# A change to a kernel

A Trainium2 kernel in raw Bass. Each change is traced through the code before it is run; then its result is given, and at the end why.

## The inputs

The reference program's inputs, by name, type and shape:

~~~text
x: float32 [4, 1024, 256]
ctx_1024: float32 [4, 64, 256]
fside_BxSxS2_0: float32 [4, 1024, 64]
mask_BxSxS2_ik1: int32 [4, 1024, 64]
L0_xattn_Wi0: float32 [1024, 512]
L0_xattn_Wh0: float32 [1024, 256]
L0_xattn_bi0: float32 [1024]
L0_xattn_bh0: float32 [1024]
L0_xattn_Wi1: float32 [1024, 256]
L0_xattn_Wh1: float32 [1024, 256]
L0_xattn_bi1: float32 [1024]
L0_xattn_bh1: float32 [1024]
L0_xattn_Wq: float32 [256, 256]
L0_xattn_Wo: float32 [256, 512]
L0_xattn_bo: float32 [256]
L0_ffn_W_in: float32 [256, 1024]
L0_ffn_b_in: float32 [1024]
L0_ffn_W_out: float32 [1024, 256]
L0_ffn_b_out: float32 [256]
L1_xattn_wq_k: float32 [256, 256]
L1_xattn_wq_b: float32 [256]
L1_xattn_wk_k: float32 [256, 256]
L1_xattn_wk_b: float32 [256]
L1_xattn_wv_k: float32 [256, 256]
L1_xattn_wv_b: float32 [256]
L1_xattn_wo_k: float32 [256, 256]
L1_xattn_wo_b: float32 [256]
L1_ffn_switch_w: float32 [256, 8]
L1_ffn_switch_b: float32 [8]
L1_ffn_w1: float32 [8, 256, 1024]
L1_ffn_b1: float32 [8, 1024]
L1_ffn_w2: float32 [8, 1024, 256]
L1_ffn_b2: float32 [8, 256]
~~~

## The kernel

This version passes the check below. Parts that the changes do not touch are left out, as marked.

~~~python
import math
import numpy as np
import concourse.bass as bass
from concourse import mybir
from concourse.alu_op_type import AluOpType as ALU
from contextlib import ExitStack
F32 = mybir.dt.float32
BF16 = mybir.dt.bfloat16
I32 = mybir.dt.int32
ACT = mybir.ActivationFunctionType
AX = mybir.AxisListType
B, T, D, S = 4, 1024, 256, 64
FF = 1024
E = 8
H, DH = 16, 16
P = 128
NT = B * T // P
# ... lines 18 to 25 left out
GATES = 4
# ... lines 27 to 37 left out
class Pool:
    def __init__(self, nc, ctx, stage, arena=None):
        self.nc, self.ctx, self.stage, self.arena = nc, ctx, stage, arena
    def sbuf(self, name, shape, dt=F32):
        if self.arena is not None:
            return self.arena.take(shape)
        return self.ctx.enter_context(self.nc.sbuf_tensor(f"{self.stage}_{name}", shape, dt))
    def psum(self, name, shape=(P, 512), dt=F32):
        return self.ctx.enter_context(self.nc.psum_tensor(f"{self.stage}_{name}", list(shape), dt))
    def sem(self, name):
        taken = self.nc.alloc_semaphore(f"{self.stage}_{name}")
        TAKEN.append(taken)
        return taken
# ... lines 51 to 59 left out
def norm_memory(pool):
# ... lines 61 to 63 left out
    m.update({f"{n}_done": pool.sem(f"norm_{n}_done") for n in ("eps", "stats", "mean_var", "std", "rstd")})
# ... lines 65 to 76 left out
def norm_scalar(nc, act, m, n, s):
    act.wait_ge(m["mean_var_done"], n)
    nc.scalar.activation(m["std"][s][:], m["mean_var"][s][:, 1:2], ACT.Sqrt, bias=m["eps"][:]).then_inc(m["std_done"], 1)
# ... lines 80 to 89 left out
def front(nc, ins, x_staged, xT_all, w):
    with ExitStack() as ctx:
# ... lines 92 to 97 left out
        bias = [m.sbuf(f"bias{i}", [P, 2, GATES, 64]) for i in range(2)]
        bo = m.sbuf("bo", [P, D])
        kp = [m.psum(f"kp{k}") for k in range(2)]
        vp = [m.psum(f"vp{k}") for k in range(2)]
        turned = [m.psum(f"turned{i}") for i in range(2)]
        zeroed, ident_done = m.sem("zeroed"), m.sem("ident_done")
        x_in = [m.sem(f"x_in{g}") for g in range(NB)]
        fold_in, scan_in, bias_in = m.sem("fold_in"), m.sem("scan_in"), m.sem("bias_in")
        folded, scaled, halved = m.sem("folded"), m.sem("scaled"), m.sem("halved")
        xn_done, turned_done, xT_done = (m.sem(n) for n in ("xn_done", "turned_done", "xT_done"))
        tile_at = lambda n: x_staged[:, n // B, n % B, :]
        with nc.Block() as block:
            @block.sync
            def _(sp):
# ... lines 112 to 118 left out
                for l in range(2):
                    for tile, name in ((bias[0], f"bi{l}"), (bias[1], f"bh{l}")):
# ... lines 121 to 136 left out
            def _(pe):
                def fold():
                    pe.wait_ge(fold_in, 64)
                    for k in range(2):
                        for c in range(KC):
                            nc.tensor.matmul(kp[k][:, 0:B * S], wq[:, c, k, :], w["ctxT"][:, c, :],
                                             start=c == 0, stop=c == KC - 1)
                        for c in range(KC):
                            last = nc.tensor.matmul(vp[k][:, 0:D], ctx_split[:, c, k, :], womt[:, c, :],
                                                    start=c == 0, stop=c == KC - 1)
                    last.then_inc(folded, 1)
                pe.wait_ge(ident_done, 1)
                for n in range(NT):
                    pe.wait_ge(xn_done, n + 1)
                    if n >= 2:
                        pe.wait_ge(xT_done, n - 1)
                    for c in range(KC):
                        last = nc.tensor.transpose(turned[n % 2][:, P * c:P * c + P], xn[n % 2][:, P * c:P * c + P], w["ident"][:])
                    last.then_inc(turned_done, 1)
                    if n == 2 * B:
                        fold()
            @block.scalar
            def _(act):
                act.wait_ge(norm["eps_done"], 1)
                for n in range(NT + 1):
                    if n < NT:
                        norm_scalar(nc, act, norm, n + 1, n % 2)
                    if n > 0:
                        act.wait_ge(turned_done, n)
                        nc.scalar.activation(xT_all[:, :, P * (n - 1):P * n],
                                             turned[(n - 1) % 2][:, 0:D].rearrange("p (c n) -> p c n", c=KC), ACT.Copy).then_inc(xT_done, 1)
                act.wait_ge(scan_in, 6 * 16)
                for name in ("wh0", "wi1", "wh1"):
                    gates = w[name][:].rearrange("p k j (g u) -> p (k j) g u", g=GATES)
                    nc.scalar.activation(gates[:, :, 0:2, :], gates[:, :, 0:2, :], ACT.Copy, scale=0.25).then_inc(halved, 1)
                    nc.scalar.activation(gates[:, :, 2, :], gates[:, :, 2, :], ACT.Copy, scale=0.5).then_inc(halved, 1)
                    nc.scalar.activation(gates[:, :, 3, :], gates[:, :, 3, :], ACT.Copy, scale=0.25).then_inc(halved, 1)
                act.wait_ge(halved, 9)
            @block.vector
            def _(dve):
                nc.vector.memset(norm["eps"][:], EPS).then_inc(norm["eps_done"], 1)
                for n in range(NT + 1):
                    if n < NT:
                        if n % B == 0:
                            dve.wait_ge(x_in[n // B], 16)
                        norm_moments(nc, dve, norm, n + 1, n % 2, tile_at(n))
                    if n > 0:
                        if n > 2:
                            dve.wait_ge(turned_done, n - 2)
                        norm_apply(nc, dve, norm, n, (n - 1) % 2, tile_at(n - 1), xn[(n - 1) % 2][:]).then_inc(xn_done, 1)
                dve.wait_ge(bias_in, 16 * 5)
                nc.vector.tensor_tensor(bias[0][:], bias[0][:], bias[1][:], ALU.add).then_inc(scaled, 1)
                dve.wait_ge(scaled, 1)
                for at, gates in ((0, slice(0, 1)), (2, slice(3, 4))):
                    nc.vector.tensor_scalar(w["bias"][:, :, at:at + 1, :], bias[0][:, :, gates, :], 0.5, None, ALU.mult).then_inc(scaled, 1)
                nc.vector.scalar_tensor_tensor(w["bias"][:, :, 1, :], bias[0][:, :, 1, :], 0.5, bias[0][:, :, 2, :],
                                               ALU.mult, ALU.add).then_inc(scaled, 1)
                dve.wait_ge(folded, 1)
                for k in range(2):
                    nc.vector.tensor_scalar(w["kp"][:, k, :, :].rearrange("p b s -> p (b s)"), kp[k][:, 0:B * S], 0.5,
                                            None, ALU.mult).then_inc(scaled, 1)
                    nc.vector.tensor_tensor(w["vp"][:, k, :, :].rearrange("p j u -> p (j u)"), vp[k][:, 0:D], bo[:],
                                            ALU.add).then_inc(scaled, 1)
                dve.wait_ge(scan_in, 6 * 16)
                for name in ("wx", "wa"):
                    halve_sigmoid_gates(nc, w[name][:].rearrange("p k j (g u) -> p (k j) g u", g=GATES), 1.0, scaled)
                nc.vector.tensor_scalar(w["woh"][:], w["woh"][:], 0.5, None, ALU.mult).then_inc(scaled, 1)
                dve.wait_ge(scaled, 13)
def scan(nc, ins, xT_all, a_hist, xres, ffn, w_out_scratch, slots_x, a_rows, w):
    U = 2
    with ExitStack() as ctx:
        m = Pool(nc, ctx, "scan")
        F, IG, O = range(3)
        GATE_F, GATE_I, GATE_G, GATE_O = range(GATES)
        BANK = (F, IG, IG, O)
        ROWS = (B, 2 * B, 2 * B, B)
        FIRST = (B, B, 0, B)
        HALVED = (GATE_O,)
        layer_sums = [m.psum(f"sums{l}", (P, 3, 512)) for l in range(2)]
        sums = [[t[:, g, :] for g in range(3)] for t in layer_sums]
        scores, a_sum = m.psum("scores"), m.psum("a_sum")
        turned = [[sums[l][g][:, 128:192] for g in range(3)] for l in range(2)]
        gates_of = [[turned[l][g].rearrange("p (k u) -> p k u", k=2) for g in range(3)] for l in range(2)]
        halved_of = lambda l, g: turned[l][g][:, 0:2 * B].rearrange("p (k b) -> p k b", k=2)
        a_sumT = a_sum[:, 128:160]
        mixed, spread_total = scores[:, 192:224], a_sum[:, 256:257]
        scanned = [m.sbuf(f"scanned{l}", [P, 2, 2, B, 3]) for l in range(2)]
        flat = [t[:].rearrange("p f k b e -> p f (k b e)") for t in scanned]
        cell = [sums[l][F][:, 256:280] for l in range(2)]
        tanh_c = [sums[l][O][:, 288:296] for l in range(2)]
        twice_c = [t.rearrange("p (v e) -> p v e", e=3)[:, :, 2] for t in cell]
        input_term = [t[:, 1].rearrange("p k b e -> p (k b) e")[:, :, 2] for t in scanned]
        f_factor = [t[:, 0, :, :, 1] for t in scanned]
        c_factor = [t[:, 0].rearrange("p k b e -> p (k b) e")[:, :, 2] for t in scanned]
        tanh_ig = [m.sbuf(f"tanh_ig{l}", [P, 2, 2, B]) for l in range(2)]
        tanh_o = [m.sbuf(f"tanh_o{l}", [P, 2, B]) for l in range(2)]
        hT = [m.sbuf(f"hT{l}", [P, 2, 3 * B]) for l in range(2)]
        aT = m.sbuf("aT", [P, 2, 3 * B])
        xT = m.sbuf("xT", [P, 2, 3 * B])
        zeros = m.sbuf("zeros", [P, 64])
        state_of = lambda tile: tile[:, :, B:2 * B]
        exps, expsT = m.sbuf("exps", [P, S]), m.sbuf("expsT", [P, B + 2 * 32])
        exps_at = [[expsT[:, 32 * k + B * (1 - half):32 * k + B * (1 - half) + 2 * B] for half in range(2)] for k in range(2)]
        from_h, a_natural = m.sbuf("from_h", [P, 32]), m.sbuf("a_natural", [P, 32])
        neg_max, total, inv = m.sbuf("neg_max", [P, 1]), m.sbuf("total", [P, 1]), m.sbuf("inv", [P, 1])
        own_rows = m.sbuf("own_rows", [P, 2 * B])
        gates_summed = [[m.sem(f"summed_{g}{l}") for g in ("f", "ig", "o")] for l in range(2)]
        gates_turned = [[m.sem(f"turned_{g}{l}") for g in ("f", "ig", "o")] for l in range(2)]
        ig_tanh, c_terms, c_done, c_kept, h_factors, h_ready = ([m.sem(f"{n}{l}") for l in range(2)]
                                                               for n in ("ig_tanh", "c_terms", "c_done", "c_kept", "h_factors", "h_ready"))
        (a_ready, x_ready, scores_done, max_done, exps_done, exps_turned, h_summed, h_kept, total_spread, a_terms, a_scaled, a_turned,
# ... lines 248 to 254 stand in the diff
        amax, scale = m.sbuf("amax", [P, 2, FC]), m.sbuf("scale", [P, 2, FC])
        back = ffn["back"]
        raw = ffn["raw"]
        raw_in, ranged, scaled, rounded, restored = (m.sem(n) for n in ("raw_in", "ranged", "scaled", "rounded", "restored"))
        seeded = [m.sem(f"seeded{l}") for l in range(2)]
        part = m.sbuf("part", [P, B, 2, P])
        stage = m.sbuf("stage", [P, B, 2, P])
        mid = m.sbuf("mid", [P, B, D])
        stats, moments = m.sbuf("stats", [P, B, 6]), m.sbuf("moments", [P, B, 2])
        held = m.sbuf("held", [P, 2])
        part_done, staged, rows_out, mid_in, folded, spread_done, moments_done, moments_kept = (m.sem(n) for n in (
            "part_done", "staged", "rows_out", "mid_in", "folded", "spread_done", "moments_done", "moments_kept"))
        with nc.Block() as block:
            @block.gpsimd
            def _(pool):
                nc.gpsimd.sem_inc(staged, 2 * B)
                with pool.Fori(1, NB) as g:
                    for b in range(B):
                        for k in range(2):
                            pool.wait_ge(a_kept, g * P)
                            pool.wait_ge(staged, 2 * B * g)
                            nc.gpsimd.tensor_copy(part[:, b, k, :], a_hist[:, bass.ds(g * P - P, P), k, b]).then_inc(part_done, 1)
            @block.sync
            def _(sp):
                for at, name in enumerate(("w_in", "w_out")):
                    sp.dma_start(raw[:, at, :, :], ins[name]).then_inc(raw_in, 16)
                for b in range(B):
                    sp.dma_start(xres[:, :, b, :], ins["x"][b].rearrange("(g p) d -> p g d", p=P)).then_inc(ffn["x_in"], 16)
                sp.dma_start(ffn["b_in"][:], ins["b_in"]).then_inc(ffn["x_in"], 16)
                sp.wait_ge(blank_made, 1)
                for n in range(SLOT_TILES):
                    sp.dma_start(slots_x[P * n:P * n + P, :], blank[:]).then_inc(blanked, 16)
                sp.wait_ge(blanked, 16 * SLOT_TILES)
                sp.wait_ge(restored, FC)
                sp.dma_start(w_out_scratch, raw[:, 1, :, :]).then_inc(ffn["w_out_kept"], 16)
                sp.wait_ge(ffn["w_out_kept"], 16)
                for g in range(1, NB):
                    sp.wait_ge(staged, 2 * B * g + 2 * B)
                    for b in range(B):
                        rows = a_rows[b, bass.ds(g * P - P, P), :].rearrange("(q r) (j k u) -> j r k q u", q=4, j=4, k=2)
                        for j in range(4):
                            for k in range(2):
                                sp.dma_start(rows[j][:, k], stage[32 * j:32 * j + 32, b, k, :].rearrange("p (q u) -> p q u", q=4)).then_inc(rows_out, 16)
                    sp.wait_ge(rows_out, ROWS_OUT * g + ROWS_OUT)
                    sp.wait_ge(folded, B * g)
                    sp.dma_start(mid[:], a_rows[:, bass.ds(g * P - P, P), :].rearrange("b p d -> p b d")).then_inc(mid_in, 16)
            @block.tensor
            def _(pe):
                def product(layer, state, weight, gates=(GATE_I, GATE_G, GATE_F, GATE_O), done=None):
                    for g in gates:
                        packed = g in HALVED
                        for half in range(2 if packed else 1):
                            first, rows = (B * (1 - half), 2 * B) if packed else (FIRST[g], ROWS[g])
                            width = 32 if packed else 64
                            for k in range(2):
                                for j in range(4):
                                    last = nc.tensor.matmul(sums[layer][BANK[g]][32 * j:32 * j + rows, 0:width],
                                                            state[:, k, first:first + rows],
                                                            weight[:, k, j, 64 * g + 32 * half:64 * g + 32 * half + width], start=False,
                                                            stop=done is not None and g != GATE_I and k == 1 and (half == 1 or not packed),
                                                            skip_group_check=True)
                        if done is not None and g != GATE_I:
                            last.then_inc(done[BANK[g]], 1)
                    return last
                def head_product(bank, state, weight):
                    for k in range(2):
                        for j in range(4):
# ... lines 322 to 330 stand in the diff
                    return last
                def step(t, last=False):
                    n = t + 1
                    pe.wait_ge(a_ready, n)
                    product(0, aT, w["wa"], done=gates_summed[0])
                    pe.wait_ge(seeded[1], n)
                    product(1, hT[1], w["wh1"])
                    pe.wait_ge(h_ready[0], n + 1)
                    product(1, hT[0], w["wi1"], done=gates_summed[1])
                    if not last:
                        pe.wait_ge(seeded[0], n + 1)
                        product(0, hT[0], w["wh0"], (GATE_F, GATE_I, GATE_G))
                    pe.wait_ge(h_ready[1], n + 1)
                    head_product(scores, state_of(hT[1]), w["kp"]).then_inc(scores_done, 1)
                    halves_product(a_sum, lambda k, half: hT[1][:, k, B * (1 - half):B * (1 - half) + 2 * B], w["woh"]).then_inc(h_summed, 1)
                    if not last:
                        product(0, hT[0], w["wh0"], (GATE_O,))
# ... lines 348 to 360 stand in the diff
                for l in range(2):
                    for bank in sums[l]:
                        last = nc.tensor.matmul(bank[:, 0:64], w["ident"][:], zeros[:], start=True, stop=True, skip_group_check=True)
                    last.then_inc(opened, 1)
                pe.wait_ge(seeded[0], 1)
                pe.wait_ge(x_ready, 1)
                product(0, xT, w["wx"]).then_inc(x_used, 1)
                with pe.Fori(0, T - 1) as t:
                    step(t)
                step(T - 1, last=True)
            @block.scalar
            def _(act):
                def take_x(t):
                    nc.scalar.activation(state_of(xT), xT_all[:, :, bass.ds(t * B, B)], ACT.Copy).then_inc(x_ready, 1)
                def seed(l, n):
                    act.wait_ge(h_ready[l], n)
                    nc.scalar.activation(layer_sums[l][:, :, 0:64], w["bias"][:, l, :, :], ACT.Copy).then_inc(seeded[l], 1)
                def step(n):
                    for l in range(2):
                        act.wait_ge(gates_turned[l][IG], n)
                        nc.scalar.activation(tanh_ig[l][:], gates_of[l][IG][:, :, 0:2 * B].rearrange("p k (f b) -> p f k b", f=2),
                                             ACT.Tanh).then_inc(ig_tanh[l], 1)
                        act.wait_ge(gates_turned[l][F], n)
                        nc.scalar.activation(f_factor[l], gates_of[l][F][:, :, 0:B], ACT.Tanh).then_inc(c_terms[l], 1)
                        act.wait_ge(gates_turned[l][O], n)
                        nc.scalar.activation(tanh_o[l][:], halved_of(l, O), ACT.Tanh).then_inc(h_factors[l], 1)
                        act.wait_ge(c_done[l], n)
                        nc.scalar.activation(tanh_c[l], twice_c[l], ACT.Tanh, scale=0.5).then_inc(h_factors[l], 1)
# ... lines 389 to 396 stand in the diff
                act.wait_ge(opened, 2)
                for l in range(2):
                    seed(l, 1)
                take_x(0)
                act.wait_ge(x_used, 1)
                take_x(1)
                step(1)
                with act.Fori(0, T // U - 1) as i:
                    t = i * U
                    for s in range(U):
                        make_a(t + s + 1)
                        act.wait_ge(x_used, t + s + 2)
                        take_x(t + s + 2)
                        step(t + s + 2)
                make_a(T - 1)
                step(T)
                make_a(T)
            @block.vector
            def _(dve):
                nc.vector.sem_inc(rows_out, ROWS_OUT)
                nc.vector.sem_inc(folded, B)
                for l in range(2):
                    for bank in sums[l]:
                        nc.vector.memset(bank[:, 0:192], 0.0)
                    nc.vector.memset(scanned[l][:, 0].rearrange("p k b e -> p (k b e)"), 0.0)
                    nc.vector.memset(scanned[l][:, 1, :, :, 0:2].rearrange("p k b e -> p (k b) e"), 1.0)
                    nc.vector.memset(hT[l][:], 0.0).then_inc(h_ready[l], 1)
                nc.vector.memset(blank[:, 0:D], 0.0)
                nc.vector.memset(blank[:, D:ROW], NOBODY).then_inc(blank_made, 1)
                nc.vector.memset(xT[:], 0.0)
                nc.vector.memset(zeros[:], 0.0)
                nc.vector.memset(scores[:, 0:S], 0.0)
                nc.vector.memset(a_sum[:, 0:S], 0.0)
                nc.vector.memset(expsT[:, 0:B], 0.0)
                for half in range(2):
                    nc.vector.tensor_copy(own_rows[:, B * half:B * half + B], w["ident"][:, 0:100:33])
                nc.vector.tensor_copy(scores[:, S:S + 1], w["off_rows"][:])
                nc.vector.memset(aT[:], 0.0).then_inc(a_ready, 1)
                dve.wait_ge(a_ready, 1)
                nc.vector.memset(mixed, 0.0)
                nc.vector.memset(spread_total, 1.0).then_inc(zeroed, 1)
                def turn(l, g, n):
                    dve.wait_ge(gates_summed[l][g], n)
                    width = 32 if g == O else 64
                    nc.vector.transpose(turned[l][g][:, 0:width], sums[l][g][:, 0:width]).then_inc(gates_turned[l][g], 1)
                def largest(at, f):
                    nc.vector.tensor_reduce(amax[:, at, f:f + 1], raw[:, at, f, :], AX.X, ALU.max, apply_absolute_value=True).then_inc(ranged, 1)
                def find_scales(gap):
                    if gap == 0:
                        dve.wait_ge(ranged, 2 * FC)
                        nc.vector.tensor_scalar(amax[:], amax[:], 1e-8, None, ALU.max).then_inc(ranged, 1)
                    if gap == 1:
                        dve.wait_ge(ranged, 2 * FC + 1)
                        nc.vector.reciprocal(scale[:], amax[:]).then_inc(ranged, 1)
                    if gap == 2:
                        nc.vector.tensor_scalar(back[:], amax[:], 1.0 / 127.0, None, ALU.mult).then_inc(ranged, 1)
                        dve.wait_ge(ranged, 2 * FC + 2)
                        nc.vector.tensor_scalar(scale[:], scale[:], 127.0, None, ALU.mult).then_inc(ranged, 1)
                def scale_weight(at, f):
                    dve.wait_ge(ranged, 2 * FC + 4)
                    nc.vector.tensor_scalar(raw[:, at, f, :], raw[:, at, f, :], scale[:, at, f:f + 1], 127.0, ALU.mult, ALU.min).then_inc(scaled, 1)
                def round_weight(at, f):
                    dve.wait_ge(scaled, 2 * f + at + 1)
                    nc.vector.tensor_scalar(raw[:, at, f, :], raw[:, at, f, :], ROUND, ROUND, ALU.add, ALU.subtract).then_inc(rounded, 1)
                def restore_weight(f):
                    dve.wait_ge(rounded, 2 * f + 2)
                    nc.vector.tensor_scalar(raw[:, 1, f, :], raw[:, 1, f, :], back[:, 1, f:f + 1], None, ALU.mult).then_inc(restored, 1)
                def range_step(f):
                    return lambda gap: largest(gap, f) if gap < 2 else None
                def scale_step(f):
                    return lambda gap: scale_weight(gap, f) if gap < 2 else None
                def round_step(f):
                    return lambda gap: round_weight(gap, f) if gap < 2 else restore_weight(f)
                def turn_part(g, b, k):
                    dve.wait_ge(part_done, 2 * B * g)
                    dve.wait_ge(rows_out, ROWS_OUT * g)
                    nc.vector.transpose(stage[:, b, k, :], part[:, b, k, :]).then_inc(staged, 1)
                def fold(g, b):
                    x = tile_of(xres, g - 1, b)
                    dve.wait_ge(mid_in, 16 * g)
                    nc.vector.tensor_tensor(x, mid[:, b, :], x, ALU.add).then_inc(folded, 1)
                def spread(g, b):
                    dve.wait_ge(folded, B * g + B)
                    nc.vector.memset(held[:, 0:1], 0.0)
                    nc.vector.bn_stats(stats[:, b, :], tile_of(xres, g - 1, b)).then_inc(spread_done, 1)
# ... lines 482 to 489 left out
                def late(g, at):
                    def between(gap):
# ... lines 492 to 497 left out
                        elif 9 <= at < 11:
                            spread(g, 2 * (at - 9) + gap)
# ... lines 500 to 504 left out
                def step(t, s, between=lambda gap: None):
# ... lines 506 to 521 left out
                    nc.vector.tensor_reduce(neg_max[:], scores[:, 0:S + 1], AX.X, ALU.max, negate=True).then_inc(max_done, 1)
                    dve.wait_ge(h_summed, n)
                    nc.vector.tensor_scalar(from_h[:], a_sum[:, 0:32], 1.0, None, ALU.mult).then_inc(h_kept, 1)
                    dve.wait_ge(exps_done, n)
                    nc.vector.transpose(expsT[:, B:], exps[:]).then_inc(exps_turned, 1)
                    dve.wait_ge(total_spread, n)
                    nc.vector.reciprocal(inv[:], spread_total).then_inc(a_terms, 1)
                    dve.wait_ge(a_terms, 2 * n)
                    nc.vector.scalar_tensor_tensor(a_natural[:], mixed, inv[:], from_h[:], ALU.mult, ALU.add).then_inc(a_scaled, 1)
# ... lines 531 to 562 left out
def add_attention_and_normalize(nc, raw, a_hist, xres, xn, norm_max, w):
    with ExitStack() as ctx:
# ... lines 565 to 573 left out
        weight_done, weight_kept, eps_done, std_done, rstd_done, shift_done = (m.sem(n) for n in (
            "weight_done", "weight_kept", "eps_done", "std_done", "rstd_done", "shift_done"))
        turned_done, sum_done, stats_done, moments_done, xn_done, row_max_done, max_done, all_done = (m.sem(n) for n in (
            "turned_done", "sum_done", "stats_done", "moments_done", "xn_done", "row_max_done", "max_done", "all_done"))
        LAST = NB - 1
        parts = (slice(0, LAST), slice(LAST, NB))
        with nc.Block() as block:
# ... lines 581 to 598 left out
            def _(act):
# ... lines 600 to 603 left out
                def deviations(part):
                    nc.scalar.activation(std[:, parts[part], :], moments[:, parts[part], :, 1], ACT.Sqrt, bias=eps[:]).then_inc(std_done, 1)
                def normalize(n):
                    g, b = n // B, n % B
                    nc.scalar.activation(xn[:, g, b, :], xres[:, g, b, :], ACT.Identity, bias=shift[:, g, b:b + 1],
# ... lines 609 to 626 left out
            def _(dve):
                nc.vector.memset(eps[:], EPS).then_inc(eps_done, 1)
                def add(b):
                    dve.wait_ge(turned_done, b + 1)
                    for k in range(2):
                        half = xres[:, LAST, b, :].rearrange("p (j k r) -> p j k r", j=4, k=2)[:, :, k, :]
                        last = nc.vector.tensor_tensor(half, turned[b][:, P * k:P * k + P].rearrange("p (j r) -> p j r", j=4), half, ALU.add)
                    last.then_inc(sum_done, 1)
                def spread(b):
                    dve.wait_ge(sum_done, b + 1)
                    nc.vector.bn_stats(stats[:, b, :], xres[:, LAST, b, :]).then_inc(stats_done, 1)
# ... lines 638 to 655 left out
                for b in range(B):
                    spread(b)
# ... lines 658 to 674 left out
def ffn_hidden(nc, ins, xn, norm_max, hidden, hidden_max, w_out_scratch, w):
    with ExitStack() as ctx:
# ... lines 677 to 685 left out
        step, scaled_done, xq_done, turned_done, high_done, low_done, sum_done, gelu_done, row_max_done, max_done, all_done = (
            m.sem(n) for n in ("step", "scaled_done", "xq_done", "turned_done", "high_done", "low_done", "sum_done",
                               "gelu_done", "row_max_done", "max_done", "all_done"))
        with nc.Block() as block:
# ... lines 690 to 722 left out
            def _(act):
# ... lines 724 to 730 left out
                def gelus(i, t):
                    g = 2 * i + t // B
                    for f in range(2 * (t % B), 2 * (t % B) + 2):
                        act.wait_ge(sum_done, FC * g + f + 1 + 2 * FC)
                        nc.scalar.activation(hidden[:, f, bass.ds(g * 4 * P, 4 * P)], summed[f % 4][:], ACT.Gelu,
                                             bias=w["b_in"][:, f:f + 1], scale=back_in[:, f:f + 1]).then_inc(gelu_done, 1)
# ... lines 737 to 774 left out
def output_and_queries(nc, ins, hidden, hidden_max, xres, q_all, w, h, arena):
    with ExitStack() as ctx:
# ... lines 777 to 784 left out
        kT = room.sbuf("kT", [P, KC, B * S])
        twice = room.sbuf("twice", [P, KC, B, 2, S])
        v = room.sbuf("v", [P, B, D])
        mask_int = room.sbuf("mask_int", [P, NB, B, S]).bitcast(I32)
# ... lines 789 to 793 left out
        step, scaled_done, hq_done, sum_done, bias_done, out_done = (
            m.sem(n) for n in ("step", "scaled_done", "hq_done", "sum_done", "bias_done", "out_done"))
        xn_done, turned_done, xT_done, q_sum_done, q_done = (
            m.sem(n) for n in ("xn_done", "turned_done", "xT_done", "q_sum_done", "q_done"))
        loaded, masks_in, masks, k_done, v_done, kT_done, doubled, built = (
            m.sem(n) for n in ("loaded", "masks_in", "masks", "k_done", "v_done", "kT_done", "doubled", "built"))
# ... lines 800 to 803 left out
        with nc.Block() as block:
# ... lines 805 to 815 left out
            def _(pool):
# ... lines 817 to 824 left out
                for at, (mask, width, count) in enumerate(((head_mask, DH, 8), (pair_mask, S, 2))):
# ... lines 826 to 832 left out
            def _(pe):
# ... lines 834 to 863 left out
                for c in range(KC):
                    for k in range(KC):
                        last = nc.tensor.matmul(k_sum[c][:, 0:B * S], h["wk"][:, k, P * c:P * c + P], h["ctxT"][:, k, :],
# ... lines 867 to 877 left out
            def _(act):
# ... lines 879 to 888 left out
                def keep_queries(i, t):
                    if t % B < B - 1:
                        return
                    for c in range(KC):
                        act.wait_ge(q_sum_done, KC * (2 * i + t // B) + c + 1 + 2 * KC)
                        nc.scalar.activation(q_all[:, c, bass.ds((2 * i + t // B) * B * P, B * P)], q_sum[c][:], ACT.Identity,
                                             bias=h["bq"][:, c:c + 1], scale=DH ** -0.5).then_inc(q_done, 1)
                in_steps(act, [(deviation, 2), (keep, 5), (keep_queries, 7)], NB // 2, 2 * B)
                for c in range(KC):
                    act.wait_ge(k_done, c + 1)
                    nc.scalar.activation(kT[:, c, :], k_sum[c][:, 0:B * S], ACT.Identity, bias=bk[:, c:c + 1]).then_inc(kT_done, 1)
            @block.vector
            def _(dve):
# ... lines 902 to 930 left out
                for c in range(KC):
                    dve.wait_ge(kT_done, c + 1)
                    for b in range(B):
                        nc.vector.tensor_tensor(h["keys"][:, c, b, :, :],
                                                kT[:, c, S * b:S * b + S].unsqueeze(1).broadcast_to([P, 8, S]),
                                                head_mask[:].unsqueeze(2).broadcast_to([P, 8, S]), ALU.mult).then_inc(built, 1)
# ... lines 937 to 947 left out
def attention(nc, xres, q_all, w, arena):
    with ExitStack() as ctx:
        m = Pool(nc, ctx, "attn", arena)
        q = [m.sbuf(f"q{i}", [P, KC, P]) for i in range(2)]
        probs = [m.sbuf(f"probs{i}", [P, H, S]) for i in range(2)]
        weighted = [m.sbuf(f"weighted{i}", [P, H, S]) for i in range(2)]
# ... lines 954 to 956 left out
        neg_high, total, inv = (([m.sbuf(f"{n}{i}", [P, H]) for i in range(2)]) for n in ("neg_high", "total", "inv"))
        scores = [m.psum(f"scores{i}", (P, KC, 512)) for i in range(2)]
        heads_of = [t[:].rearrange("p c (h s) -> p (c h) s", s=S) for t in scores]
        turned = [m.psum(f"turned{i}") for i in range(2)]
        mixed, y = m.psum("mixed"), m.psum("y")
        lone_done = m.sem("lone_done")
        (q_ready, scores_done, added, high_done, shifted, exp_done, total_done, inv_done, grouped, weighted_done,
         turned_done, pT_done, mixed_done, mixedT_done, y_done, bias_done, out_done) = (m.sem(n) for n in (
             "q_ready", "scores_done", "added", "high_done", "shifted", "exp_done", "total_done", "inv_done", "grouped",
             "weighted_done", "turned_done", "pT_done", "mixed_done", "mixedT_done", "y_done", "bias_done", "out_done"))
        number = lambda g, b: B * g + b + 1
        with nc.Block() as block:
            @block.tensor
            def _(pe):
# ... lines 971 to 975 left out
                def score(g, b):
                    pe.wait_ge(q_ready, number(g, b))
                    pe.wait_ge(lone_done, LONE * number(g, b))
                    for c in range(KC):
                        last = nc.tensor.matmul(scores[b % 2][:, c, :], q[b % 2][:, c, :], w["keys"][:, c, b, :, :].rearrange("p h s -> p (h s)"),
                                                start=True, stop=True)
                    last.then_inc(scores_done, 1)
                def turn(g, b):
                    n = number(g, b)
                    pe.wait_ge(weighted_done, n + 2)
                    for half in range(2):
                        pe.wait_ge(pT_done, 2 * n + half - 1)
                        for c in range(4):
                            heads = slice(8 * half + 2 * c, 8 * half + 2 * c + 2)
                            last = nc.tensor.transpose(turned[half][:, P * c:P * c + P],
                                                       weighted[b % 2][:, heads, :].rearrange("p h s -> p (h s)"), w["ident"][:])
                        last.then_inc(turned_done, 1)
                def mix(g, b):
# ... lines 994 to 996 left out
                    for c in range(8):
                        rows = slice(32 * (c % 4), 32 * (c % 4) + 32)
                        last = nc.tensor.matmul(mixed[rows, P * (c // 4):P * (c // 4) + P], w["values"][:, b, 32 * c:32 * c + 32],
# ... lines 1000 to 1010 left out
            def _(act):
# ... lines 1012 to 1017 left out
                def lone_exps(g, b):
                    act.wait_ge(shifted, number(g, b) + 2)
                    for h in range(LONE):
                        nc.scalar.activation(probs[b % 2][:, h, :], heads_of[b % 2][:, h, :], ACT.Exp, bias=neg_high[b % 2][:, h:h + 1],
                                             accum_out=total[b % 2][:, h:h + 1]).then_inc(lone_done, 1)
                def exps(g, b):
                    nc.scalar.activation(probs[b % 2][:, LONE:H, :], probs[b % 2][:, LONE:H, :], ACT.Exp).then_inc(exp_done, 1)
                def keep_turned(g, b):
                    n = number(g, b)
                    act.wait_ge(mixed_done, n)
                    for half in range(2):
                        act.wait_ge(turned_done, 2 * n + 3 + half)
                        nc.scalar.activation(pT[:, 4 * half:4 * half + 4, :].rearrange("p c n -> p (c n)"), turned[half][:],
                                             ACT.Copy).then_inc(pT_done, 1)
                def keep_mixed(g, b):
                    act.wait_ge(mixed_done, number(g, b) + 1)
                    nc.scalar.activation(mixedT[b % 2][:].rearrange("p c n -> p (c n)"), mixed[:, 0:D], ACT.Copy).then_inc(mixedT_done, 1)
                in_steps(act, [(fetch, 0), (keep_turned, 3), (lone_exps, 1), (keep_mixed, 3), (exps, 1)])
            @block.vector
            def _(dve):
                nc.vector.sem_inc(grouped, 2)
                nc.vector.sem_inc(weighted_done, 2)
                def shift(g, b):
# ... lines 1041 to 1043 left out
                    nc.vector.tensor_tensor(heads_of[s], heads_of[s], tile_of(w["neg"], g, b).unsqueeze(1).broadcast_to([P, H, S]),
# ... lines 1045 to 1049 left out
                    nc.vector.tensor_tensor(probs[s][:, LONE:H, :], heads_of[s][:, LONE:H, :],
                                            neg_high[s][:, LONE:H].unsqueeze(2).broadcast_to([P, H - LONE, S]), ALU.add).then_inc(shifted, 1)
                def sums(g, b):
                    n = number(g, b)
                    dve.wait_ge(exp_done, n)
                    nc.vector.tensor_reduce(total[b % 2][:, LONE:H], probs[b % 2][:, LONE:H, :], AX.X, ALU.add).then_inc(total_done, 1)
                    dve.wait_ge(weighted_done, n)
                    dve.wait_ge(total_done, n)
                    nc.vector.reciprocal(inv[b % 2][:], total[b % 2][:]).then_inc(inv_done, 1)
# ... lines 1059 to 1065 left out
            def _(pool):
                nc.gpsimd.sem_inc(turned_done, 4)
                def weigh(g, b):
# ... lines 1069 to 1074 left out
                    nc.gpsimd.tensor_tensor(weighted[s][:], probs[s][:],
                                            tile_of(w["group_prob"], g, b).unsqueeze(1).broadcast_to([P, H, S]), ALU.mult).then_inc(grouped, 1)
                    pool.wait_ge(grouped, n + 2)
                    pool.wait_ge(inv_done, n)
                    nc.gpsimd.tensor_tensor(weighted[s][:], weighted[s][:], inv[s][:].unsqueeze(2).broadcast_to([P, H, S]),
                                            ALU.mult).then_inc(weighted_done, 1)
                in_steps(pool, [(weigh, 2)])
def route(nc, ins, xres, rows, slot, expert, slots_x, x_rows, w):
    with ExitStack() as ctx:
# ... lines 1084 to 1088 left out
        before, ones = m.sbuf("before", [P, P]), m.sbuf("ones", [P, P])
        down, tile_no = m.sbuf("down", [P, E]), m.sbuf("tile_no", [P, SLOT_TILES])
        number_int = m.sbuf("number_int", [P, SLOT_TILES], I32)
        logits, exps, picked = (m.sbuf(n, [P, NT, E]) for n in ("logits", "exps", "picked"))
        one_hot, upto = m.sbuf("one_hot", [P, NT, E]), m.sbuf("upto", [P, NT, E])
        top, total, pick = (m.sbuf(n, [P, NT]) for n in ("top", "total", "pick"))
# ... lines 1095 to 1102 left out
        loaded, const, xn_done, turned_done, xT_done, sum_done, logits_done, step, exp_done, counted = (
            m.sem(n) for n in ("loaded", "const", "xn_done", "turned_done", "xT_done", "sum_done", "logits_done", "step",
                               "exp_done", "counted"))
        xn_kept = m.sem("xn_kept")
        tokens_kept = m.sem("tokens_kept")
        with nc.Block() as block:
# ... lines 1109 to 1157 left out
            def _(act):
# ... lines 1159 to 1174 left out
                nc.scalar.activation(exps[:], logits[:], ACT.Exp).then_inc(exp_done, 1)
            @block.vector
            def _(dve):
# ... lines 1178 to 1207 left out
                then(nc.vector.tensor_reduce(total[:], exps[:], AX.X, ALU.add), 7)
                then(nc.vector.reciprocal(rows[:, :, D + 1], total[:]), 8)
                dve.wait_ge(counted, 1)
                then(nc.vector.tensor_copy(picked[:].rearrange("p n e -> p (n e)"), count[:, 0:NT * E]), 9)
                nc.vector.memset(exps[:], 1.0).then_inc(step, 1)
                dve.wait_ge(step, 10)
                for e in range(E):
                    nc.vector.tensor_tensor_scan(upto[:, :, e], exps[:, :, e], picked[:, :, e], 0.0, ALU.mult, ALU.add).then_inc(step, 1)
# ... lines 1216 to 1219 left out
                then(nc.vector.tensor_tensor_scan(tile_end[:], exps[:, 0, :], tiles[:], 0.0, ALU.mult, ALU.add), k + 3)
# ... lines 1221 to 1233 left out
def scatter(nc, ins, rows, slot, slots_x, w):
    sent = Pool(nc, None, "scatter").sem("sent")
# ... lines 1236 to 1246 left out
def experts(nc, ins, expert, slots_x, x_rows, out_rows, w):
    with ExitStack() as ctx:
# ... lines 1249 to 1251 left out
        before = [m.sbuf(f"before{i}", [P, D]) for i in range(2)]
        xT = m.sbuf("xT", [P, KC, P])
        bias = [m.sbuf(f"bias{i}", [P, FF + D]) for i in range(B)]
# ... lines 1255 to 1260 left out
        x_in = [m.sem(f"x_in{i}") for i in range(B)]
        bias_in = [m.sem(f"bias_in{i}") for i in range(B)]
        stored = [m.sem(f"stored{i}") for i in range(2)]
        before_in = [m.sem(f"before_in{i}") for i in range(2)]
        token_done, biased, cleared = m.sem("token_done"), m.sem("biased"), m.sem("cleared")
        x_turned_done, xT_done, h_sum_done, h_done, gelu_done, h_turned_done, hT_done, y_sum_done, y_done = (
            m.sem(n) for n in ("x_turned_done", "xT_done", "h_sum_done", "h_done", "gelu_done", "h_turned_done", "hT_done",
# ... lines 1268 to 1271 left out
        with nc.Block() as block:
            @block.sync
            def _(sp):
                sp.sem_inc(x_turned_done, B)
                sp.sem_inc(y_done, B)
                def load(g, b):
# ... lines 1278 to 1282 left out
                    sp.dma_start(bias[b][:], ins["b12"][bass.ds(e, 1), :].rearrange("a n -> (a n)").partition_broadcast(P)).then_inc(bias_in[b], 16)
# ... lines 1284 to 1308 left out
            def _(pe):
# ... lines 1310 to 1320 left out
                def up_product(g, b):
# ... lines 1322 to 1325 left out
                    for half in range(2):
                        for c in range(KC):
                            last = nc.tensor.matmul(h_sum[half][:], xT[:, c, :],
                                                    w["w1"][:, bass.ds(e, 1), c, 512 * half:512 * half + 512].rearrange("p a n -> p (a n)"),
                                                    start=c == 0, stop=c == KC - 1)
                    last.then_inc(h_sum_done, 1)
                def turn(g, b):
                    n = number(g, b)
                    pe.wait_ge(gelu_done, n)
                    for half in range(2):
                        pe.wait_ge(hT_done, 2 * n - 1 + half)
                        for c in range(4):
                            f = 4 * half + c
                            last = nc.tensor.transpose(h_turned[half][:, P * c:P * c + P], hidden[b % 2][:, P * f:P * f + P], w["ident"][:])
# ... lines 1340 to 1352 left out
            def _(act):
# ... lines 1354 to 1363 left out
                def keep_hidden(g, b):
                    n = number(g, b)
                    act.wait_ge(y_sum_done, n)
                    for half in range(2):
                        act.wait_ge(h_turned_done, 2 * n - 1 + half + 4)
                        nc.scalar.activation(hT[:, 4 * half:4 * half + 4, :].rearrange("p c n -> p (c n)"), h_turned[half][:],
# ... lines 1370 to 1372 left out
            def _(dve):
                nc.vector.sem_inc(h_turned_done, 4)
                def add_bias(g, b):
# ... lines 1376 to 1381 left out
                    for half in range(2):
                        at = slice(512 * half, 512 * half + 512)
                        last = nc.vector.tensor_tensor(hidden[b % 2][:, at], h_sum[half][:], bias[b][:, at], ALU.add)
                    last.then_inc(h_done, 1)
                def finish(g, b):
# ... lines 1387 to 1389 left out
                    nc.vector.tensor_tensor(y[b % 2][:], y_sum[:, 0:D], bias[b][:, FF:FF + D], ALU.add).then_inc(biased, 1)
# ... lines 1391 to 1395 left out
def build(nc, ins, out):
# ... lines 1397 to 1401 left out
    with ExitStack() as whole:
# ... lines 1403 to 1405 left out
        with ExitStack() as ffn:
            m = Pool(nc, ffn, "ffn")
            xn = m.sbuf("xn", [P, NB, B, D])
            w = {"ident": ident, "w_in": m.sbuf("w_in", [P, KC, FF], BF16), "back": m.sbuf("back", [P, 2, FC]),
                 "b_in": m.sbuf("b_in", [P, FC]), "x_in": m.sem("x_in"), "moments": m.sbuf("moments", [P, NB, B, 2]), "w_out_kept": m.sem("w_out_kept"), "out_in": m.sem("out_in")}
# ... lines 1411 to 1415 left out
            with ExitStack() as recurrent:
                a_hist = Pool(nc, recurrent, "a").sbuf("hist", [P, T, 2, B])
                raw = w["raw"] = Pool(nc, recurrent, "ffn").sbuf("raw", [P, 2, FC, D])
                with ExitStack() as ctx:
                    m = Pool(nc, ctx, "rec")
                    r = {"ident": ident, "ctxT": m.sbuf("ctxT", [P, KC, B * S])}
                    for name in ("wx", "wa", "wh0", "wi1", "wh1"):
                        r[name] = m.sbuf(name, [P, 2, 4, GATES * 64])
                    for name in ("kp", "woh", "vp"):
                        r[name] = m.sbuf(name, [P, 2, 4, 64])
                    r["bias"] = m.sbuf("bias", [P, 2, 3, 64])
# ... lines 1427 to 1431 left out
            with ExitStack() as ctx:
# ... lines 1433 to 1439 left out
                h = {"ident": ident, "wq": tail.take([P, KC, D]), "ctxT": tail.take([P, KC, B * S]), "wk": tail.take([P, KC, D]),
                     "wv": m.sbuf("wv", [P, KC, D]), "wo": m.sbuf("wo", [P, KC, D]), "bq": m.sbuf("bq", [P, KC]),
                     "bo_heads": m.sbuf("bo_heads", [P, D]), "neg": arena.take([P, NB, B, S]), "group_prob": arena.take([P, NB, B, S]),
                     "keys": arena.take([P, KC, B, 8, S]), "values": arena.take([P, B, D])}
# ... lines 1444 to 1446 left out
        with ExitStack() as ctx:
            m = Pool(nc, ctx, "moe")
            w = {"ident": ident, "w1": m.sbuf("w1", [P, E, KC, FF]), "w2": m.sbuf("w2", [P, E, FC, D]), "loaded": m.sem("loaded"), "loaded_down": m.sem("loaded_down"), "x_kept": m.sem("x_kept")}
# ... lines 1450 to 1456 left out
def lay_out(inputs):
# ... lines 1458 to 1461 left out
    def from_state(weight):
        g = gate_blocks(weight).reshape(GATES, 4, 64, 4, 2, 32)
        return g.transpose(3, 5, 4, 1, 0, 2).reshape(P, 2, 4, GATES * 64)
    def chunked(weight):
        return weight.reshape((-1, P) + weight.shape[1:]).swapaxes(0, 1)
    def bias_rows(bias):
        rows = np.zeros((4, 32, GATES, 64), bias.dtype)
        blocks = gate_blocks(bias)
        for g, first in ((0, 0), (1, 0), (2, B)):
            rows[:, first:first + B, g, :] = blocks[g][:, None, :]
        for g in (3,):
            for half in range(2):
                rows[:, B * half:B * half + B, g, 0:32] = blocks[g][:, None, 32 * half:32 * half + 32]
        return rows.reshape(P, GATES, 64)
    wi0, wo = a["L0_xattn_Wi0"], a["L0_xattn_Wo"]
    out = {
        "x": a["x"],
        "x_steps": a["x"].transpose(1, 0, 2).reshape(T * B, D),
        "ctxT": chunked(a["ctx_1024"].transpose(2, 0, 1).reshape(D, B * S)),
# ... lines 1481 to 1517 left out
~~~

## The check

Each version is built for the chip and then run in the instruction-level simulator with its race detector on. The run must end, and the outputs must be finite and agree with the reference within bounds. A version can fail by a data race, a semaphore race, a deadlock, NaN or inf, wrong values, a read of memory that it has not written, or a refusal by the build. The simulator fills memory that was never written with NaN and refuses most reads of bytes that still belong to an earlier tile.

## Change 1, to the kernel above

~~~diff
--- before.py
+++ after.py
@@ -248,7 +248,8 @@
          a_kept, zeroed) = (m.sem(n) for n in (
              "a_ready", "x_ready", "scores_done", "max_done", "exps_done", "exps_turned", "h_summed", "h_kept", "total_spread",
              "a_terms", "a_scaled", "a_turned", "a_kept", "zeroed"))
-        opened, x_used = m.sem("opened"), m.sem("x_used")
+        opened, x_used, total_done = m.sem("opened"), m.sem("x_used"), m.sem("total_done")
+        summands = m.sbuf("summands", [P, S])
         blank = m.sbuf("blank", [P, ROW])
         blank_made, blanked = m.sem("blank_made"), m.sem("blanked")
         ROWS_OUT = 16 * B * 4 * 2
@@ -322,9 +323,11 @@
                             last = nc.tensor.matmul(bank[32 * j:32 * j + B, 0:64], state[:, k, :], weight[:, k, j, :],
                                                     start=k == 0, stop=k == 1, skip_group_check=True)
                     return last
-                def halves_product(bank, state, weight):
+                def halves_product(bank, state, weight, behind_first=lambda: None):
                     for half in range(2):
                         for k in range(2):
+                            if half == 0 and k == 1:
+                                behind_first()
                             for j in range(4):
                                 last = nc.tensor.matmul(bank[32 * j:32 * j + 2 * B, 0:32], state(k, half), weight[:, k, j, 32 * half:32 * half + 32],
                                                         start=half == 0 and k == 0, stop=half == 1 and k == 1, skip_group_check=True)
@@ -348,13 +351,14 @@
                         pe.wait_ge(x_ready, n + 1)
                         product(0, xT, w["wx"], (GATE_F, GATE_I))
                     pe.wait_ge(h_kept, n)
-                    pe.wait_ge(exps_done, n)
-                    for j in range(4):
-                        spread = nc.tensor.matmul(spread_total[32 * j:32 * j + 2 * B, :], own_rows[:], total[:], start=True, stop=True,
-                                                  skip_group_check=True)
-                    spread.then_inc(total_spread, 1)
                     pe.wait_ge(exps_turned, n)
-                    halves_product(mixed, lambda k, half: exps_at[k][half], w["vp"]).then_inc(a_terms, 1)
+                    def spread():
+                        pe.wait_ge(total_done, n)
+                        for j in range(4):
+                            spread = nc.tensor.matmul(spread_total[32 * j:32 * j + 2 * B, :], own_rows[:], total[:], start=True, stop=True,
+                                                      skip_group_check=True)
+                        spread.then_inc(total_spread, 1)
+                    halves_product(mixed, lambda k, half: exps_at[k][half], w["vp"], spread).then_inc(a_terms, 1)
                     if not last:
                         product(0, xT, w["wx"], (GATE_G, GATE_O)).then_inc(x_used, 1)
                 pe.wait_ge(zeroed, 1)
@@ -389,8 +393,8 @@
                         nc.scalar.activation(c_factor[l], twice_c[l], ACT.Copy, scale=0.5).then_inc(c_kept[l], 1)
                         seed(l, n + 1)
                     act.wait_ge(max_done, n)
-                    nc.scalar.activation(exps[:], scores[:, 0:S], ACT.Exp, bias=neg_max[:],
-                                         accum_out=total[:]).then_inc(exps_done, 1)
+                    nc.scalar.activation(exps[:], scores[:, 0:S], ACT.Exp, bias=neg_max[:]).then_inc(exps_done, 1)
+                    nc.scalar.activation(summands[:], scores[:, 0:S], ACT.Exp, bias=neg_max[:], accum_out=total[:]).then_inc(total_done, 1)
                 def make_a(n):
                     act.wait_ge(a_turned, n)
                     nc.scalar.activation(state_of(aT), a_sumT[:, 0:2 * B].rearrange("p (k b) -> p k b", k=2), ACT.Tanh).then_inc(a_ready, 1)
~~~

### Trace

1. The diff, hunk by hunk.
 - Hunk 1 adds the semaphore `total_done` and the SBUF tensor `summands` [128, 64] fp32.
 - Hunk 2 gives `halves_product` a callback, called once at `half == 0 and k == 1`, before that trip's four matmuls.
 - Hunk 3 drops `pe.wait_ge(exps_done, n)`. It moves the four `spread_total` matmuls (bank `a_sum`, column 256) into the callback, behind a wait on `total_done`.
 - Hunk 4 splits the Exp on the scalar engine. The first writes `exps` and raises `exps_done`. The second reads `scores[:, 0:S]` again, writes `summands` and `total`, and raises `total_done`.

2. Hunk 1, names and space. `summands` takes 64 × 4 = 256 bytes per partition. The total cannot be formed, because the lines of `build` that allocate `xres` and others are left out; the growth is small. `total_done` is a new name within stage "scan"; no other printed semaphore or buffer there has it, and the attention stage's name carries another prefix.

3. Hunk 4, operands. Is `accum_out=total[:]` with output `summands` legal? The input is PSUM fp32 [128, 64], the output SBUF [128, 64], and bias `neg_max` is [128, 1]. The old instruction had the same forms with `exps` as output. `summands` is never read, so it needs no earlier writer. `total` receives the same sum of the same exponentials, so its value does not change.

4. Hunk 3, who guards `total`? In step n=1 the tensor engine reaches the callback and waits `total_done` >= 1, raised by the second Exp of step 1. In a middle step, n=500, it waits 500, and in the last, 1024. Only the second Exp raises the semaphore, once per step, so the values agree. Rewriting `total` in step n+1 follows `max_done` n+1, hence `scores_done` n+1, which the tensor engine raises after its step-n spread; matmuls complete in program order. The same chain orders the rewrites of `neg_max` and `summands`.

5. Hunk 3, the dropped wait on `exps_done`. Does anything still need it? `pe.wait_ge(exps_turned, n)` remains, and the vector engine raises that after `dve.wait_ge(exps_done, n)`. The first Exp of step n is therefore still finished before the product starts. This says nothing about the second Exp, taken up in step 8.

6. Deadlock. In trip n the tensor engine issues four `mixed` matmuls, then waits for `total_done`. The second Exp needs only `max_done` n, already met when the first Exp ran, and no later tensor instruction. The vector engine waits `total_spread` n after its transpose; the spread then comes. `a_terms` still gets one increment from the reciprocal and one from the last product matmul, so `dve.wait_ge(a_terms, 2 * n)` meets 2n as before. No cycle appears in the printed waits.

7. Accumulation flags. Does the spread, with `start=True`, break the open `mixed` group? `mixed, spread_total = scores[:, 192:224], a_sum[:, 256:257]`: the two lie in separate PSUM tensors, each a full 512-column bank of fp32. By the Trainium skill's page on PSUM, `first_mm` clears bits only over the bank it writes and the quadrants it touches. The spread clears bits in `a_sum`, while the group sits in `scores`; its k=1 matmuls still add. Within `a_sum`, `pe.wait_ge(h_kept, n)` comes first, so the vector engine's read of `a_sum[:, 0:32]` has ended.

8. The `scores` bank. Which accesses are live when the first `mixed` matmuls run? Trip n=1:
 - Scalar: the first Exp reads `scores[:, 0:64]` and raises `exps_done` to 1. The second Exp follows and reads `scores[:, 0:64]` on all 128 partitions.
 - Vector: `dve.wait_ge(exps_done, n)` passes at 1; the transpose of `exps` into `expsT` raises `exps_turned` to 1. It touches SBUF only and has no wait on the second Exp.
 - Tensor: `h_kept` >= 1 and `exps_turned` >= 1 pass. Then half=0, k=0, j=0..3 write `scores` columns 192:224 at partitions 32j to 32j+7. Only then does k become 1, and `behind_first()` wait for `total_done` >= 1.
 The k=0 matmuls thus start with no edge from the second Exp. Columns 0:64 and 192:224 do not overlap, but both lie in one 2 KiB bank, and the four writes fall in all four quadrants that the Exp reads.

9. Could another line close it? `exps_turned` covers the first Exp only. `h_kept` comes from the read of `a_sum`, before the vector engine's wait for `exps_done`. The scalar queue's order puts the second Exp after the first and orders nothing against the tensor engine. `total_done` is waited for, but four matmuls late. In the old code the single Exp's completion preceded every `mixed` matmul, through both `exps_done` and `exps_turned`.

10. Can the two overlap in time? By the Trainium skill's ScalarE timings, an activation with one pointer bias takes about 280 ns + 0.833 × 64, about 333 ns. The transpose runs on another engine over 64 columns; its duration for this shape is not given exactly. The second Exp starts close behind the first, so overlap is plausible, and no order excludes it on any schedule. The PSUM page states that a tensor write and a scalar read in one bank and quadrant at once raise a collision even at disjoint columns, and are not arbitrated. This stands as a finding.

11. Same question for the middle and last trips. n=500 and n=1024 run the same lines, so the pair recurs in all 1024 steps. After the callback, the remaining matmuls are ordered behind the second Exp. The next `head_product(scores, ...)` comes later still, so those accesses are safe.

12. The vector engine's other accesses near here. The reciprocal reads `spread_total` in `a_sum` while the tensor engine finishes `mixed` in `scores`: different banks. Its read of `mixed` follows `a_terms` 2n, hence `total_done`. Lines 506 to 521 and 531 to 562 are left out and are not relied on.

13. Weighing. Counts, values, flags and operands hold. The one fault is the unordered pair in the `scores` bank: the second Exp's read against the four k=0 `mixed` writes, present from the first step. The forecast is a PSUM bank conflict reported as a data race. The remaining doubt is whether the detector treats disjoint columns of one bank as a conflict on this schedule.

Verdict before the run: it fails with a data race (chance of passing: 13 in 100).

### Result

The version failed with a data race.

~~~text
PsumBankConflict: PSUM bank conflict (core 0): PE WRITE(scan_scores) and the earlier Activation READ(scan_scores) both use PSUM bank 6, partitions 0-31, and nothing orders them: the earlier instruction is Activation instruction #91 and engine PE is only synchronized with Activation instructions through #90.
Prior Instruction I-1658 : ACT Activation out=[dt.float32@scan_summands_set:[[64, 128], [1, 64]], dt.float32@scan_total_set:[[1, 128], [1, 1]]] in=[dt.float32@scan_scores_set:[[512, 128], [1, 64]], dt.float32@scan_neg_max_set:[[1, 128], [1, 1]], 1, 0] func=ActivationFunctionType.Exp  update:S[scan_total_done]++1
Current Instruction I-1406 :  PE Matmult wait:S[scan_exps_turned]>=R[PE_tmp_1194] out=[dt.float32@scan_scores_set+192:[[512, 8], [1, 32]]] in=[dt.float32@rec_vp_set:[[512, 128], [1, 32]], dt.float32@scan_expsT_set+4:[[68, 128], [1, 8]]] start_tensor_calc=True stop_tensor_calc=False tile_size=(128, 32) tile_position=(0, 0) 
~~~

## Trying a fix

Step 8 found this fault. Activation #91, the Exp that writes `scan_summands`, is the earlier READ in bank 6; the `scan_scores_set+192` Matmult is the k=0, j=0 `mixed` write, with PE synchronized only through #90. Exchanging the two result banks keeps the late `total_done` wait.

~~~diff
--- before.py
+++ after.py
@@ -220,5 +220,5 @@
         halved_of = lambda l, g: turned[l][g][:, 0:2 * B].rearrange("p (k b) -> p k b", k=2)
         a_sumT = a_sum[:, 128:160]
-        mixed, spread_total = scores[:, 192:224], a_sum[:, 256:257]
+        mixed, spread_total = a_sum[:, 192:224], scores[:, 256:257]
         scanned = [m.sbuf(f"scanned{l}", [P, 2, 2, B, 3]) for l in range(2)]
         flat = [t[:].rearrange("p f k b e -> p f (k b e)") for t in scanned]
~~~

The early `mixed` writes now enter `a_sum`, whose read for `from_h` ended before `h_kept`. The spread enters `scores` only after `total_done`, behind both Exps. Columns 192:224 miss `a_sumT` at 128:160, and the groups keep separate banks. Next-step writes follow `a_ready`, likely through the omitted transpose after `a_scaled`. No count or allocation changes. The remaining risk is an access in omitted vector lines, judged small. Chance of passing: 90 in 100.

The patched version passed the check.

The run confirms that the exchanged banks leave no reported conflict and keep the outputs within bounds; the patched version was not run on a chip. The patch cures the fault and gives up no part of the change: the early `mixed` matmuls may still run beside the second Exp. A `total_done` wait before `halves_product` would also order the pair, but would lose that overlap. The forecast's link through the transpose after `a_scaled` is a guess at left-out lines.

## Why change 1 failed

The Trainium skill's page on PSUM gives the rule: a matmul write and a scalar read in one bank and quadrant collide if they overlap, disjoint columns included, so a chip would be exposed too (not run). Before the change, the single Exp raised `exps_done` after its only read of `scores`, and every `mixed` write came after that.

The trace in hindsight. The forecast of the failure was right, and steps 8 and 9 decided it.

Step 4's link from `max_done` back to `scores_done` rests on left-out lines ahead of the `neg_max` reduction, so step 12's remark that lines 506 to 521 are not relied on holds for step 12 alone. Step 10's overlap was an estimate, and the message reports missing order, not timing. Step 13's doubt, whether disjoint columns of a bank count as a conflict, is settled for the checker.

Step 7 kept the spread and the `mixed` group in separate banks. The patched version keeps that property with the two exchanged, so the spread's `start=True` still clears no bits of the open group.

To carry over. When one PSUM reader is split in two, check which of the two each later writer of that bank waits for; disjoint columns do not separate engines in one bank and quadrant, and a wait placed inside a callback protects only the matmuls after it.
